# Two-layer graph attention network over a dense adjacency of 8192 nodes

A Trainium2 kernel in raw Bass, and a series of changes to it. Each change is traced through the code, then its result is given.

The fast program runs the five queues side by side, and named semaphores are what order them against each other. GpSimd gathers adjacency pieces into `NA` = 6 buffers, and the scalar engine turns each piece into edge bytes in `pack_bytes` while `accum_out` adds its edge count into `cnt`. The vector engine turns the bytes, forms a weight tile for each of `T` = 64 blocks in a ring of `RING` = 4, and the tensor engine sums these tiles against `h_all`, whose column `F` yields the row sums. In layer 0 `scales` makes `inv`, the edge count over the row sum, and `scaled` applies it to the sums in PSUM before the residual is added. `judge` collects a verdict in `path`, which selects whether the general program recomputes the result.

## The inputs

The reference program's inputs, by name, type and shape:

~~~text
x: float32 [8192, 128]
adj: int32 [8192, 8192]
L0_gnn_W: float32 [128, 128]
L0_gnn_a: float32 [256, 1]
L1_gnn_W: float32 [128, 128]
L1_gnn_a: float32 [256, 1]
~~~

## The kernel

This version passes the check below. Parts that the changes do not touch are left out, as marked.

~~~python
from contextlib import ExitStack
import concourse.bass as bass
from concourse import mybir
ALU = mybir.AluOpType
ACT = mybir.ActivationFunctionType
AX = mybir.AxisListType
F32 = mybir.dt.float32
BF16 = mybir.dt.bfloat16
U8 = mybir.dt.uint8
U16 = mybir.dt.uint16
I32 = mybir.dt.int32
N = 8192
F = 128
P = 128
T = N // P
FZ = F + 1
HZ = F + 3
ALPHA = 0.2
THR = 1e-4
EPS = 1e-5
CH = 2048
NC = N // CH
SLOTS = 2
BP = P // 4
ADJS = 3
ACCS = 3
UJ = 8
U = T // UJ
UC = U // NC
Q = 16
QT = T // Q
QN = QT * P
XP = 8
XQ = 4
UN = 6
LEAD = 4
LOOPS = (T - LEAD) // UN
G = 8
GW = G * P
NG = T // G
BK = 4
HALVES = 2
COLS = 2
LC = N // BK // COLS
CT = T // COLS
SBT = 8
SUBS = CT // SBT
NSUB = T // SBT
PIECES = HALVES * BK * BK
ORDER = [3, 0, 1, 2, 4, 5, 6, 7]
KEPT = COLS * ORDER[0]
PASSES = list(range(NG * COLS)) + [KEPT + 1] + [COLS * g + c for g in ORDER[1:] for c in range(COLS)]
NA = 6
ER = 5
RING = 4
FOLDS = 8
CB = CH // P
STEEP = 200.0
FAST_SPREAD = 85.0
SHIFT = 30.0
MARGIN = 0.01
SMALL = 1e-30
NEVER = 1e30
def kernel_program(nc, x, adj, W0, a0, W1, a1, out):
    ctx = ExitStack()
    def sb(name, shape, dt=F32):
        return ctx.enter_context(nc.sbuf_tensor(name, shape, dt))
    def ps(name, cols):
        return ctx.enter_context(nc.psum_tensor(name, [P, cols], F32))
    sems = {}
    def sem(name):
        if name not in sems:
            sems[name] = ctx.enter_context(nc.semaphore(name))
        return sems[name]
    with ctx:
        arena = sb("arena", [P, 5 * N])
        def part(start, size):
            return arena[:, start:start + size]
# ... lines 79 to 93 left out
        WT = sb("WT", [P, P])[:]
# ... lines 95 to 107 left out
        quarter_counts = sb("quarter_counts", [P, BK, G])
        inv = sb("inv", [P, G])
        fl = sb("fl", [P, G])
        mean_row = sb("mean_row", [P, F])
        sd_col = sb("sd_col", [P, T, 3])
        D_col = sb("D_col", [P, T])
        rho_col = sb("rho_col", [P, T])
        r_col = sb("r_col", [P, T])
        low_exp = sb("low_exp", [P, 2])
        at_risk = sb("at_risk", [P, T])
        path = sb("path", [P, 1], I32)
        lin = sb("lin", [P, T])
        top = sb("top", [P, 1])
        low = sb("low", [P, 1])
        base = sb("base", [P, 1])
        exp_bias = sb("exp_bias", [P, 3])
        flag = sb("flag", [P, 3])
        z_part = sb("z_part", [P, SLOTS, NC])
        cnt_part = sb("cnt_part", [P, SLOTS, NC])
        v_part = sb("v_part", [P, NC])
        v_top = sb("v_top", [P, 4])
# ... lines 129 to 131 left out
        theta = sb("theta", [P, UN])
        scale = sb("scale", [P, UN])
        empty = sb("empty", [P, UN])
        x_res = rows_of[:, 0:ACCS, :]
# ... lines 136 to 141 left out
        def bank(i, banks=1):
            return psum[:, i * 512:(i + banks) * 512]
# ... lines 144 to 146 left out
        x_mid = nc.dram_tensor("x_mid", [N, F], F32, kind="Internal").ap()
        h_mid = nc.dram_tensor("h_mid", [N, F], F32, kind="Internal").ap()
        r_mid = nc.dram_tensor("r_mid", [1, N], F32, kind="Internal").ap()
        h1_mid = nc.dram_tensor("h1_mid", [NG - 1, P, GW], F32, kind="Internal").ap()
        d_mid = nc.dram_tensor("d_mid", [1, N], F32, kind="Internal").ap()
        edgesT = nc.dram_tensor("edgesT", [SUBS, P, SBT * GW], U8, kind="Internal").ap()
# ... lines 153 to 189 left out
        extreme_spread = sem(p + "extreme_spread")
        lin_ready = sem(p + "lin_ready")
        r_ready = sem(p + "r_ready")
        exps_ready = sem(p + "exps_ready")
        diag_ready = sem(p + "diag_ready")
        r_spread = sem(p + "r_spread")
        r_turned = sem(p + "r_turned")
        rows_ready = sem(p + "rows_ready")
        r_stored = sem(p + "r_stored")
        r_loaded = [sem(p + f"r_loaded{i}") for i in range(3)]
        mean_ready = sem(p + "mean_ready")
        mean_done = sem(p + "mean_done")
        risk_ready = sem(p + "risk_ready")
        risk_spread = sem(p + "risk_spread")
        chain = sem(p + "vector_chain")
        links = [0]
        edges_loaded = sem(p + "edges_loaded")
        h_folded = sem(p + "h_folded")
        formed = sem(p + "formed")
# ... lines 209 to 233 left out
        TP = T // XP
        def tiles(ap):
            return ap.rearrange("p (t f) -> p t f", t=G)
        def eight_of(ap, i):
            return ap.rearrange("(g p t) f -> g p t f", g=NG, p=P)[i]
        def quarters(ap, i):
            c, t = divmod(i * TP, CT)
            four = ap.rearrange("(c b t j) f -> c b j t f", c=COLS, b=BK, j=BP)
            return [(slice(b * BP, (b + 1) * BP), four[c, b, :, t:t + TP, :]) for b in range(BK)]
        def part_of(layer, i):
            return slice(i * TP, (i + 1) * TP)
        def zT_ps(layer, i):
            return bank(2 * (i % 2) if layer == 0 else 4 * (i % 2), 2)
        def h_ps(layer, i, half):
            b = 4 + 2 * half if layer == 0 else 4 * (i % 2) + 2 * (1 - half)
            return bank(b, 2).rearrange("p (t c) -> p t c", c=256)[:, :, 0:HZ]
        def half_of(i, half):
            return slice(i * TP + half * TP // 2, i * TP + (half + 1) * TP // 2)
# ... lines 252 to 256 left out
        def acc_tile(g, k):
            b = bank(g % 2 * (G // 2) + k // 2)
            return b[:, k % 2 * 256:k % 2 * 256 + FZ]
        def sums_of(g):
            four = bank(g % 2 * (G // 2), G // 2).rearrange("p (k c) -> p k c", c=256)
            return four[:, :, F]
        def counts_at(g):
            return bank(g % 2 * (G // 2))[:, 160:160 + G]
        def r_of(layer, g):
            row = g if layer == 0 else ORDER[g]
            r = r_ps if g == 0 else r_row[:, row * GW:(row + 1) * GW]
            return r.rearrange("p (k n) -> p k n", k=BK)
        def piece(n):
            g, c = divmod(PASSES[n // PIECES], COLS)
            r = n % PIECES
            h, k, a = r // (BK * BK), r // BK % BK, r % BK
            return g, c, h, k, a
        def load_piece(pool, n):
            g, c, h, k, a = piece(n)
            if n >= NA:
                pool.wait_ge(masked, n - NA + 1)
            column = ((g * G + 2 * k + h) * BK + a) * COLS + c
            pool.indirect_dma_start(adj_in[n % NA], None, adj_pieces,
                                    bass.IndirectOffsetOnAxis(ap=piece_rows[:, column:column + 1], axis=0))\
                .then_inc(adj_in_loaded[n % NA], 16)
        def mask_piece(act, n):
            g, c, h, k, a = piece(n)
            act.wait_ge(adj_in_loaded[n % NA], 16 * (n // NA + 1))
            if n >= PIECES and k == 0 and a == 0:
                act.wait_ge(turned, turn_number(n // PIECES - 1, h, SUBS - 1))
            into = cnt[g % 2][:, a, 2 * k + h, c:c + 1] if n < NG * COLS * PIECES else None
            nc.scalar.activation(pack_bytes[h][:, k, a], adj_in[n % NA], ACT.Sigmoid, bias=half_step[:, 0:1], scale=STEEP,
                                 accum_out=into).then_inc(masked, 1)
        def turn_number(turn, h, s):
            return turn * HALVES * SUBS + h * SUBS + s + 1
        def place(turn, s):
            return (turn if turn < NG * COLS else turn + 1) * SUBS + s
        def slot(place):
            return place % ER
        def turn_edges(dve, turn, h, s):
            at = place(turn, s)
# ... lines 298 to 304 left out
        def pool_fast(pool):
            steps = [0]
            def step(ins):
                steps[0] += 1
                ins.then_inc(index_made, 1)
                pool.wait_ge(index_made, steps[0])
# ... lines 311 to 322 left out
            indices(0, 0, G)
            pool.wait_ge(x_loaded[XP // 2 - 1], 16 * BK)
            for n in range(len(PASSES) * PIECES):
                load_piece(pool, n)
                if n == 2:
                    pool.wait_ge(x_loaded[XP - 1], 16 * BK)
                if n == PIECES + PIECES // 2:
                    indices(0, G, CT)
                    indices(1, 0, CT)
        def load_x(eng, i, which):
            for q, block in quarters(x, i)[2 * which:2 * which + 2]:
                eng.dma_start(x_all[q, part_of(0, i), :], block).then_inc(x_loaded[i], 16)
        def sync_fast(sp):
            def load_weights(layer, W_in, a_in):
                sp.dma_start(W_exts[layer][:, 0:F], W_in).then_inc(w_loaded[layer], 16)
                sp.dma_start(a_threes[layer][:, 0:1], a_in[0:F, :]).then_inc(w_loaded[layer], 16)
                sp.dma_start(a_threes[layer][:, 1:2], a_in[F:2 * F, :]).then_inc(w_loaded[layer], 16)
            def store_kept(s):
                sp.wait_ge(turned, turn_number(KEPT, HALVES - 1, s))
                sp.dma_start(edgesT[s], edge_blocks[:, slot(place(KEPT, s))]).then_inc(edges_stored, 16)
            def load_kept(s):
                at = NG * NSUB + s
                sp.wait_ge(formed, (at - ER + 1) * SBT)
                sp.dma_start(edge_blocks[:, slot(at)], edgesT[s]).then_inc(edges_loaded, 16)
            def store_x(g):
                sp.wait_ge(out_ready, g + 1)
                sp.dma_start(eight_of(x_mid, g), tiles(ye)).then_inc(x_stored, 16)
            def load_xr(g):
                if g >= 1:
                    sp.wait_ge(z_turned[1], g)
                for q, block in quarters(x, g):
                    sp.dma_start(tiles(xr)[q], block).then_inc(xr_loaded, 16)
            def store_h1(i):
                sp.wait_ge(h_kept[1], 2 * (i + 1))
                sp.dma_start(h1_mid[i], ye).then_inc(h1_stored, 16)
            def store_r(layer):
                sp.wait_ge(rows_ready, layer + 1)
                sp.dma_start(r_mid.rearrange("o (t p) -> (o t) p", p=P), r_rows[0:T, :]).then_inc(r_stored, 16)
                sp.wait_ge(r_stored, 16 * (layer + 1))
            def load_r(i, c):
                sp.dma_start(r_row[:, c], r_mid[:, c].partition_broadcast(P)).then_inc(r_loaded[i], 16)
            load_weights(0, W0, a0)
            for i in range(XP):
                load_x(sp, i, 0)
                if i == 3:
                    load_weights(1, W1, a1)
            store_r(0)
            load_r(0, slice(GW, 3 * GW))
            load_xr(0)
            sp.wait_ge(formed, T // 2)
            load_r(1, slice(3 * GW, N))
            for g in range(1, NG):
                store_x(g - 1)
                load_xr(g)
                store_h1(g - 1)
                if g == KEPT // COLS - 1:
                    for s in range(SUBS):
                        store_kept(s)
            def store_out(g):
                sp.wait_ge(acc_read, NG + g + 1)
                for q, block in quarters(out, ORDER[g]):
                    sp.dma_start(block, tiles(xo)[q]).then_inc(out_stored, 16)
            def load_residual(g):
                if g >= 1:
                    sp.wait_ge(acc_read, NG + g)
                sp.dma_start(tiles(xr), eight_of(x_mid, ORDER[g])).then_inc(res_loaded, 16)
            sp.wait_ge(edges_stored, 16 * SUBS)
            for s in range(SUBS):
                load_kept(s)
            sp.wait_ge(h1_stored, 16 * (NG - 1))
            sp.wait_ge(hr_ready, NG)
            sp.wait_ge(summed, NG * T)
            for i in range(NG - 1):
                sp.dma_start(h_all[:, part_of(1, i), 0:F], h1_mid[i].rearrange("p (t f) -> p t f", f=F))\
                    .then_inc(h1_loaded, 16)
            store_x(NG - 1)
            store_r(1)
            load_r(2, slice(0, N))
            sp.wait_ge(x_stored, 16 * NG)
            sp.wait_ge(z_turned[1], NG)
            for g in range(NG):
                load_residual(g)
                if g >= 1:
                    store_out(g - 1)
            store_out(NG - 1)
            sp.wait_ge(out_stored, 16 * BK * NG)
        def scalar_fast(act):
            def deviation(layer, no, c):
                act.wait_ge(var_ready[layer], no + 1)
                nc.scalar.activation(std[:, c], var[:, c], ACT.Sqrt).then_inc(std_ready[layer], 1)
            def keep_first_zT(i):
                act.wait_ge(z_turned[0], i + 1)
                if i >= 2:
                    act.wait_ge(h_done[0], 2 * (i - 1))
                nc.scalar.activation(zTs[i % 2], zT_ps(0, i), ACT.Relu).then_inc(zT_ready[0], 1)
            def keep_zT(i):
                act.wait_ge(z_turned[1], i + 1)
                nc.scalar.activation(yy, zT_ps(1, i), ACT.Relu, accum_out=z_sums[:, i:i + 1])\
                    .then_inc(zT_ready[1], 1)
            def keep_h(i):
                if i < NG - 1:
                    act.wait_ge(x_stored, 16 * (i + 1))
                for half in range(2):
                    act.wait_ge(h_done[1], 2 * i + half + 1)
                    ps = h_ps(1, i, half)
                    nc.scalar.activation(sd_next[:, half_of(i, half), :], ps[:, :, F:F + 3], ACT.Identity)\
                        .then_inc(sd_kept, 1)
                    into = tiles(ye)[:, half * TP // 2:(half + 1) * TP // 2, :] if i < NG - 1 \
                        else h_all[:, half_of(i, half), 0:F]
                    nc.scalar.activation(into, ps[:, :, 0:F], ACT.Identity).then_inc(h_kept[1], 1)
            def elu(g):
                act.wait_ge(acc_read, g + 1)
                if g >= 1:
                    act.wait_ge(h1_stored, 16 * g)
                nc.scalar.activation(ye, yy, ACT.Relu, scale=-1.0).then_inc(y_neg_ready, 1)
                act.wait_ge(y_neg_ready, g + 1)
                nc.scalar.activation(ye, ye, ACT.Exp, scale=-1.0).then_inc(y_exp_ready, 1)
            def make_hr(g):
                act.wait_ge(h_folded, g + 1)
                if g >= 1:
                    act.wait_ge(acc_read, g)
                for t in range(G):
                    b = g * G + t
                    last = nc.scalar.activation(tiles(hr)[:, t, :], h_all[:, b, 0:F], ACT.Identity,
                                                scale=D_inv[:, b:b + 1])
                last.then_inc(hr_ready, 1)
            def exps(layer):
                d = sds[layer][:, :, 1]
                act.wait_ge(lin_ready, layer + 1)
                nc.scalar.activation(r_col[:], lin[:], ACT.Exp, scale=ALPHA - 1.0).then_inc(r_ready, 1)
                nc.scalar.activation(D_col[:], d, ACT.Exp, scale=ALPHA, bias=exp_bias[:, 0:1])
                nc.scalar.activation(rho_col[:], d, ACT.Exp, scale=1.0 - ALPHA, bias=exp_bias[:, 1:2])\
                    .then_inc(exps_ready, 1)
                if layer == 0:
                    nc.scalar.activation(D_inv[:], d, ACT.Exp, scale=-ALPHA, bias=exp_bias[:, 2:3])
                    nc.scalar.activation(low_exp[:, 0:1], low[:], ACT.Exp, scale=ALPHA, bias=exp_bias[:, 0:1])
                    nc.scalar.activation(low_exp[:, 1:2], low[:], ACT.Exp, scale=1.0 - ALPHA, bias=exp_bias[:, 1:2])
            zT_at = {3: 0, 4: 1, 7: 2, 8: 3}
            for i in range(XP):
                load_x(act, i, 1)
            act.wait_ge(set_up, 1)
            deviation(0, 0, slice(0, T // 2))
            for i in range(PIECES):
                if i == 6:
                    deviation(0, 1, slice(T // 2, T))
                if i in zT_at:
                    keep_first_zT(zT_at[i])
                if i == PIECES - 2:
                    exps(0)
                mask_piece(act, i)
            for s in range(1, NG * COLS + 1):
                for i in range(PIECES):
                    if s % COLS == 0 and i == 8:
                        make_hr(s // COLS - 1)
                    if s % COLS == 0 and s >= 4 and i == 18:
                        deviation(1, s // COLS - 2, part_of(1, s // COLS - 2))
                    if s % COLS == 0 and s >= 4 and i == 29:
                        keep_zT(s // COLS - 2)
                    mask_piece(act, s * PIECES + i)
                    if s % COLS == 0 and s >= 4 and i == PIECES - 1:
                        keep_h(s // COLS - 2)
                    if s % COLS == 1 and s >= 3 and i == BK * BK:
                        elu((s - 3) // COLS)
            elu(NG - 1)
            deviation(1, NG - 1, part_of(1, NG - 1))
            keep_zT(NG - 1)
            keep_h(NG - 1)
            exps(1)
            for n in range((NG * COLS + 1) * PIECES, len(PASSES) * PIECES):
                mask_piece(act, n)
        def tensor_fast(pe):
            def join_counts(g):
                pe.wait_ge(quartered, g + 1)
                for a in range(BK):
                    last = nc.tensor.matmul(counts_at(g), rows_of[:, a, :], quarter_counts[:, a, :],
                                            start=False, stop=(a == BK - 1), skip_group_check=True)
                last.then_inc(counted, 1)
            def turn_W(layer):
                pe.wait_ge(w_loaded[layer], 48)
                if layer == 1:
                    pe.wait_ge(WT_ready, 1)
                nc.tensor.transpose(bank(6)[:, 0:P], W_exts[layer][:, 0:F], ident[:]).then_inc(W_turned, 1)
            def join_Wa(layer):
                pe.wait_ge(WT_ready, layer + 1)
                if layer == 1:
                    pe.wait_ge(W_ext_ready, 1)
                nc.tensor.matmul(bank(7)[:, 0:3], WT, a_threes[layer][:], start=True, stop=True).then_inc(Wa_done, 1)
# ... lines 510 to 528 left out
            def spread(layer):
# ... lines 530 to 538 left out
                last.then_inc(r_spread, 1)
                nc.tensor.transpose(rT_ps[0:T, 0:P], r_col[:], ident[:]).then_inc(r_turned, 1)
            def sum_tiles(layer, g):
                for j in range(T):
                    m = (layer * NG + g) * T + j
                    if j == 0 and layer * NG + g >= 2:
                        pe.wait_ge(acc_read, layer * NG + g - 1)
                        pe.wait_ge(h_kept[1], 2 * (g - 1) if layer == 0 else 2 * NG)
                    if g == 0 and j % (T // FOLDS) == 0:
                        pe.wait_ge(h_folded, layer * FOLDS + j // (T // FOLDS) + 1)
# ... lines 549 to 587 left out
        def vector_fast(dve):
            def link(ins):
                links[0] += 1
                ins.then_inc(chain, 1)
                dve.wait_ge(chain, links[0])
            def keep_WT(layer):
                dve.wait_ge(W_turned, layer + 1)
                nc.vector.tensor_copy(WT, bank(6)[:, 0:P]).then_inc(WT_ready, 1)
                dve.wait_ge(Wa_done, layer + 1)
                nc.vector.tensor_copy(W_exts[layer][:, F:F + 3], bank(7)[:, 0:3]).then_inc(W_ext_ready, 1)
            def statistics(source, i):
                for t in range(TP):
                    last = nc.vector.bn_stats(st[:, i * TP + t, :], source[:, t, :])
                return last
# ... lines 602 to 624 left out
            def x_part(i):
                return x_all[:, part_of(0, i), :]
            def first_statistics(i):
                dve.wait_ge(x_loaded[i], 16 * BK)
                return statistics(x_part(i), i)
            def keep_zT(i):
                dve.wait_ge(z_turned[0], i + 1)
                if i >= 2:
                    dve.wait_ge(h_done[0], 2 * (i - 1))
                nc.vector.tensor_scalar(zTs[i % 2], zT_ps(0, i), 0.0, None, ALU.max).then_inc(zT_ready[0], 1)
            def keep_h(i):
                for half in range(2):
                    dve.wait_ge(h_done[0], 2 * i + half + 1)
                    nc.vector.tensor_copy(h_all[:, half_of(i, half), :], h_ps(0, i, half)).then_inc(h_kept[0], 1)
            def extreme_values(layer):
# ... lines 640 to 647 left out
                if layer == 0:
                    nc.vector.tensor_scalar(invalid[:], sd[:, :, 2], 0.0, None, ALU.is_equal)
                else:
                    nc.vector.tensor_scalar(invalid[:], d, 0.0, None, ALU.mult)
                link(nc.vector.tensor_reduce(extremes[:, 1:2], d, AX.X, ALU.min))
                nc.vector.tensor_scalar(extremes[:, 1:2], extremes[:, 1:2], -1.0, None, ALU.mult)
                nc.vector.tensor_reduce(extremes[:, 2:3], invalid[:], AX.X, ALU.max).then_inc(extremes_ready, 1)
                dve.wait_ge(extremes_turned, layer + 1)
                link(nc.vector.tensor_reduce(extreme[0:3, :], spread_ps[0:3, 0:P], AX.X, ALU.max))
                nc.vector.tensor_scalar(extreme_diag[0:3, :], ident[0:3, 0:3], extreme[0:3, 0:1], None, ALU.mult)\
                    .then_inc(extreme_ready, 1)
                dve.wait_ge(extreme_spread, layer + 1)
                nc.vector.tensor_copy(top[:], spread_ps[:, P:P + 1])
                nc.vector.tensor_copy(flag[:, 1:2], spread_ps[:, P + 2:P + 3])
                link(nc.vector.tensor_scalar(low[:], spread_ps[:, P + 1:P + 2], -1.0, None, ALU.mult))
                nc.vector.tensor_scalar(exp_bias[:, 0:1], top[:], -ALPHA, SHIFT, ALU.mult, ALU.add)
                nc.vector.tensor_scalar(exp_bias[:, 1:2], top[:], ALPHA - 1.0, None, ALU.mult)
                if layer == 0:
                    nc.vector.tensor_scalar(exp_bias[:, 2:3], top[:], ALPHA, -SHIFT, ALU.mult, ALU.add)
                nc.vector.tensor_scalar(lin[:], sd[:, :, 0], top[:, 0:1], 0.0, ALU.add, ALU.max)\
                    .then_inc(lin_ready, 1)
            def diagonals(layer):
                first = 0 if layer == 0 else ORDER[0]
                dve.wait_ge(r_ready, layer + 1)
                nc.vector.tensor_tensor(r_diag.rearrange("p (t m) -> p t m", m=P),
                                        ident[:].rearrange("p (o m) -> p o m", o=1).to_broadcast([P, G, P]),
                                        r_col[:, first * G:(first + 1) * G].rearrange("p (t o) -> p t o", o=1).to_broadcast([P, G, P]),
                                        ALU.mult).then_inc(diag_ready, 1)
            def keep_rows(layer):
                dve.wait_ge(r_turned, layer + 1)
                if layer == 1:
                    dve.wait_ge(r_stored, 16)
                nc.vector.tensor_copy(r_rows[0:T, :], rT_ps[0:T, 0:P]).then_inc(rows_ready, 1)
            def judge(layer):
                link(nc.vector.tensor_tensor(flag[:, 2:3], top[:], low[:], ALU.subtract))
                link(nc.vector.tensor_scalar(flag[:, 2:3], flag[:, 2:3], FAST_SPREAD, None, ALU.is_gt))
                if layer == 0:
                    link(nc.vector.tensor_tensor(verdict[:], flag[:, 2:3], flag[:, 1:2], ALU.max))
                else:
                    link(nc.vector.tensor_tensor(flag[:, 2:3], flag[:, 2:3], flag[:, 1:2], ALU.max))
                    link(nc.vector.tensor_tensor(verdict[:], verdict[:], flag[:, 2:3], ALU.max))
                    dve.wait_ge(risk_spread, 1)
                    link(nc.vector.tensor_scalar(flag[:, 1:2], risk_ps[:, 0:1], 0.0, None, ALU.is_gt))
                    link(nc.vector.tensor_tensor(verdict[:], verdict[:], flag[:, 1:2], ALU.max))
                    nc.vector.tensor_copy(path[:], verdict[:])
            def fold(layer, i):
                D = D_col[:].rearrange("p (t o) -> p t o", o=1)
                if i == 0:
                    nc.vector.tensor_copy(h_all[:, :, F:FZ], D)
                c = slice(i * T // FOLDS, (i + 1) * T // FOLDS)
                nc.vector.tensor_tensor(h_all[:, c, 0:F], h_all[:, c, 0:F], D[:, c].to_broadcast([P, T // FOLDS, F]),
                                        ALU.mult).then_inc(h_folded, 1)
            def scales(g):
                mine = slice(g * G, (g + 1) * G)
                nc.vector.tensor_scalar(fl[:], r_col[:, mine], low_exp[:, 1:2], low_exp[:, 0:1], ALU.max, ALU.mult)
                dve.wait_ge(summed, (g + 1) * T)
                link(nc.vector.tensor_scalar(inv[:], sums_of(g), SMALL, None, ALU.max))
                nc.vector.scalar_tensor_tensor(at_risk[:, mine], sums_of(g), THR * 1.001, fl[:], ALU.mult, ALU.is_gt)
                link(nc.vector.reciprocal(inv[:], inv[:]))
                dve.wait_ge(counted, g + 1)
                link(nc.vector.tensor_tensor(inv[:], inv[:], counts_at(g), ALU.mult))
                dve.wait_ge(hr_ready, g + 1)
                if g >= 1:
                    dve.wait_ge(h_done[1], 2 * g)
            def scaled(g, k):
                cols = slice(k * F, (k + 1) * F)
                return nc.vector.scalar_tensor_tensor(yy[:, cols], acc_tile(g, k)[:, 0:F], inv[:, k:k + 1],
                                                      hr[:, cols], ALU.mult, ALU.add)
            def finish_0(g, step):
                if step == 0:
# ... lines 718 to 759 left out
            def form_tiles(layer, g, between):
                for j in range(T):
# ... lines 762 to 770 left out
                    nc.vector.scalar_tensor_tensor(wTs[m % RING].rearrange("p (k n) -> p k n", k=BK), r_of(layer, g),
                                                   rho_col[:, j:j + 1], edge_bytes[:, slot(m // SBT), j % SBT],
                                                   ALU.max, ALU.mult).then_inc(formed, 1)
                    between(j)
            def fold_next(layer, g, j):
                if g == 0 and j % (T // FOLDS) == 0 and j < T - T // FOLDS:
                    fold(layer, j // (T // FOLDS) + 1)
            def turn_next(layer, g, j):
                chunk = (layer * NG + g) * COLS + j // CT + 1
                turn = chunk if layer == 0 else chunk - 1
                if j % CT in turn_at and chunk != NG * COLS and turn < len(PASSES):
                    h, s = turn_at[j % CT]
                    at = place(turn, s)
                    if at >= ER:
                        dve.wait_ge(formed, (at - ER + 1) * SBT)
                    turn_edges(dve, turn, h, s)
            turn_at = {15: (0, 0), 17: (0, 1), 19: (0, 2), 24: (0, 3), 25: (1, 0), 27: (1, 1), 29: (1, 2), 31: (1, 3)}
            turn_late = {1: (1, 1), 3: (1, 2), 5: (1, 3)}
            finish_at = {5: 0, 7: 1, 9: 2, 34: 3, 36: 4, 37: 5, 44: 6, 45: 7, 46: 8}
            nc.vector.memset(half_step[:], -STEEP / 2)
            nc.vector.memset(a_threes[0][:, 2:3], 1.0)
            nc.vector.memset(a_threes[1][:, 2:3], 1.0)
            nc.vector.memset(ones[:], 1.0).then_inc(set_up, 1)
            link(nc.vector.memset(rows_of[:], 0.0))
            dve.wait_ge(ident_made, 2)
            link(nc.vector.tensor_reduce(one_each[:], ident[:].rearrange("p (b i) -> p i b", b=BK), AX.X, ALU.add))
            for a in range(BK):
                nc.vector.tensor_copy(rows_of[:, a, a * BP:(a + 1) * BP], one_each[:])
            keep_WT(0)
            for i in range(XP // 2):
                last = first_statistics(i)
            link(last)
            variance(0, slice(0, T // 2))
            first_statistics(4)
            inverse(0, 0, slice(0, T // 2))
            normalise(0, 0, x_part(0), x_part(0))
            normalise(0, 1, x_part(1), x_part(1))
# ... lines 808 to 833 left out
            keep_h(7)
            extreme_values(0)
            diagonals(0)
            dve.wait_ge(exps_ready, 1)
            fold(0, 0)
            turn_edges(dve, 0, 1, 0)
            dve.wait_ge(r_spread, 1)
            for g in range(NG):
                if g in (1, 3):
                    dve.wait_ge(r_loaded[g // 2], 16)
                def between(j):
                    fold_next(0, g, j)
                    if g == 0 and j == 0:
                        keep_rows(0)
                    if g == 0 and j == 2:
                        judge(0)
                    if g == 0 and j in turn_late:
                        turn_edges(dve, 0, *turn_late[j])
                    if g >= 1 and j in finish_at:
                        finish_0(g - 1, finish_at[j])
                    turn_next(0, g, j)
                    if j == 38:
                        nc.vector.tensor_reduce(quarter_counts[:], cnt[g % 2][:], AX.X, ALU.add).then_inc(quartered, 1)
# ... lines 857 to 859 left out
            extreme_values(1)
            diagonals(1)
            dve.wait_ge(exps_ready, 2)
            dve.wait_ge(h1_loaded, 16 * (NG - 1))
            dve.wait_ge(h_kept[1], 2 * NG)
            fold(1, 0)
            dve.wait_ge(r_spread, 2)
            for g in range(NG):
                if g == 1:
                    dve.wait_ge(r_loaded[2], 16)
                def between(j):
                    fold_next(1, g, j)
                    if g == 0 and j == 0:
                        keep_rows(1)
                    if g == 0 and j == 2:
                        nc.vector.tensor_reduce(flag[:, 0:1], at_risk[:], AX.X, ALU.max).then_inc(risk_ready, 1)
                        link(nc.vector.tensor_reduce(z_sum_all, z_sums[:], AX.X, ALU.add))
                        nc.vector.tensor_scalar(mean_cols, ones[:], z_sum_all, 1.0 / N, ALU.mult, ALU.mult)\
                            .then_inc(mean_ready, 1)
                    if g == 0 and j == 12:
                        dve.wait_ge(mean_done, 1)
                        nc.vector.tensor_copy(mean_row[:], mean_ps[:, 0:F])
                        judge(1)
                    if g >= 1 and j == 3:
                        finish_1(g - 1)
                    turn_next(1, g, j)
# ... lines 886 to 890 left out
                def _(sp):
                    sync_fast(sp)
                @block.scalar
                def _(act):
                    scalar_fast(act)
                @block.tensor
                def _(pe):
                    tensor_fast(pe)
                @block.vector
                def _(dve):
                    vector_fast(dve)
                @block.gpsimd
                def _(pool):
                    pool_fast(pool)
        def general_prepare(layer, x_in, W_in, a_in):
# ... lines 906 to 917 left out
            WT = part(at, P)
# ... lines 919 to 936 left out
            def wait(eng, sm, per_layer, value):
                eng.wait_ge(sm, layer * per_layer + value)
# ... lines 939 to 963 left out
            TQ = T // XQ
            def sync_rows(sp):
# ... lines 966 to 968 left out
                for i in range(XQ):
                    c = slice(i * TQ, (i + 1) * TQ)
                    sp.dma_start(x_all[:, c, :], x_view[:, c, :]).then_inc(x_loaded[i], 16)
                if first:
                    for q in range(Q):
# ... lines 974 to 981 left out
            def vector_rows(dve):
                links = [0]
                def link(ins):
                    links[0] += 1
                    ins.then_inc(chain, 1)
                    dve.wait_ge(chain, links[0])
                def variance(i):
                    wait(dve, x_loaded[i], 16, 16)
                    c = slice(i * TQ, (i + 1) * TQ)
                    for t in range(i * TQ, (i + 1) * TQ):
# ... lines 992 to 1010 left out
                def normalise(q):
                    for t in range(q * QT, (q + 1) * QT):
                        last = nc.vector.tensor_scalar(hn[:, t, :], x_all[:, t, :], mean[:, t:t + 1],
                                                       rstd[:, t:t + 1], ALU.subtract, ALU.mult)
                    last.then_inc(hn_ready, 1)
# ... lines 1016 to 1034 left out
                nc.vector.tensor_scalar(extremes[:, 1:2], extremes[:, 1:2], -1.0, None, ALU.mult)
                nc.vector.tensor_reduce(extremes[:, 2:3], invalid, AX.X, ALU.max).then_inc(extremes_ready, 1)
                nc.vector.scalar_tensor_tensor(d_valid, invalid, -NEVER, d, ALU.mult, ALU.add)\
                    .then_inc(d_valid_ready, 1)
# ... lines 1039 to 1055 left out
            def scalar_rows(act):
                def deviation(i):
                    c = slice(i * TQ, (i + 1) * TQ)
                    wait(act, var_ready, XQ, i + 1)
                    nc.scalar.activation(std[:, c], var[:, c], ACT.Sqrt).then_inc(std_ready, 1)
                def keep(q):
                    tiles = slice(q * QT, (q + 1) * QT)
# ... lines 1063 to 1114 left out
            def pool_rows(pool):
                pass
            return sync_rows, scalar_rows, tensor_rows, vector_rows, pool_rows
        def general_path(layer, x_in, x_to):
# ... lines 1119 to 1122 left out
            LK = 2 * NC
# ... lines 1124 to 1145 left out
            SHIFT_LINKS = 4
            TILE_LINKS = SHIFT_LINKS + (3 if first else 1)
            FINISH_LINKS = 3
            RES = 32 if first else 16
# ... lines 1150 to 1153 left out
            def chunk(c):
                return slice(c * CH, (c + 1) * CH)
# ... lines 1156 to 1163 left out
            def wait(eng, sm, it, per_step, value):
                if value > 0:
                    eng.wait_ge(sm, it * (UN * per_step) + value)
            def runs(st, lag):
                return 0 <= st - lag < T
            def wait_adj(eng, it, st, i):
                no = st * LK + i
                eng.wait_ge(adj_loaded[no % ADJS], it * (UN * LK // ADJS * 16) + (no // ADJS + 1) * 16)
            def wait_slot(eng, it, st, c):
                wait(eng, turned, it, U, (st - SLOTS) * U + (c + 1) * UC if st >= SLOTS else 0)
            def wait_moved(eng, it, st, u):
                if u < 0:
                    st, u = st - 1, u + U
                wait(eng, by_act, it, U, (st - 1) * U + u + 1 if st >= 1 else 0)
            def sync_rows(sp):
                def step(it, st):
                    for i in range(LK):
# ... lines 1181 to 1189 left out
                        if i == 3 and runs(st, 1):
# ... lines 1191 to 1193 left out
                            if first:
                                sp.dma_start(h_res[:, b], h_view[it * UN + (st - 1)]).then_inc(res_loaded[b], 16)
                sp.dma_start(d_row, d_mid.partition_broadcast(P)).then_inc(d_loaded, 16)
                if first:
                    sp.dma_start(h_all[:, :, 0:F], h_mid.rearrange("(t p) f -> p t f", p=P)).then_inc(h_restored, 16)
# ... lines 1199 to 1201 left out
            def scalar_rows(act):
                def move_unit(it, st, u):
                    if runs(st, 1):
                        wait(act, turned, it, U, (st - 1) * U + u + 1)
                        wait(act, summed, it, U, (st - 1) * U + u - 1)
                        nc.scalar.activation(wT[u % 2], turn[u % 2], ACT.Identity)\
                            .then_inc(by_act, 1)
                def step(it, st):
                    for c in range(NC):
                        for u in range(c * UC, (c + 1) * UC):
                            move_unit(it, st, u)
                        if first and c == 1 and runs(st, 2):
                            wait(act, acc_read, it, 1, st - 1)
                            wait(act, rest_link, it, 2, (st - 3) * 2 + 1)
                            nc.scalar.activation(y_exp[:], y[:], ACT.Relu, scale=-1.0).then_inc(y_neg_ready, 1)
                            wait(act, y_neg_ready, it, 1, st - 1)
                            nc.scalar.activation(y_exp[:], y_exp[:], ACT.Exp, scale=-1.0).then_inc(y_exp_ready, 1)
                    if runs(st, 0):
                        wait(act, m_ready, it, 1, st + 1)
# ... lines 1221 to 1249 left out
                def step(it, st):
                    if runs(st, 1):
                        for u in range(U + 1):
                            if u < U:
                                turn_unit(it, st, u)
                            if u >= 1:
                                sum_unit(it, st, u - 1)
# ... lines 1257 to 1259 left out
            def vector_rows(dve):
                def link(ins, sm, it, per_step, value):
                    ins.then_inc(sm, 1)
                    wait(dve, sm, it, per_step, value)
                def tlink(ins, it, st, i):
                    link(ins, tile_link, it, TILE_LINKS, st * TILE_LINKS + i)
                def flink(ins, it, st, i):
                    link(ins, finish_link, it, FINISH_LINKS, (st - 2) * FINISH_LINKS + i)
                def probe(it, st, c):
# ... lines 1269 to 1273 left out
                    wait(dve, adj_used, it, LK, st * LK + c + 1)
                    nc.vector.tensor_reduce(v_part[:, c:c + 1], w, AX.X, ALU.max).then_inc(probe_link, 1)
                    wait(dve, probe_link, it, NC, st * NC + c + 1)
                    nc.vector.tensor_scalar(w, w, 0.0, None, ALU.is_gt, ALU.add,
# ... lines 1278 to 1289 left out
                def lrelu(it, st, c):
                    w = weights[st % SLOTS][:, chunk(c)]
                    nc.vector.tensor_scalar(w, d_row[:, chunk(c)], sd_col[:, bass.ds(it * UN + st, 1), 0], None,
                                            ALU.add).then_inc(lrelu_link, 1)
                    wait(dve, lrelu_link, it, NC, st * NC + c + 1)
                    nc.vector.scalar_tensor_tensor(w, w, ALPHA, w, ALU.mult, ALU.max).then_inc(lrelu_done, 1)
                def mask(it, st, c):
                    w = weights[st % SLOTS][:, chunk(c)]
# ... lines 1298 to 1314 left out
                def threshold(it, st, c):
                    w = weights[st % SLOTS][:, chunk(c)]
                    nc.vector.scalar_tensor_tensor(w, w, theta[:, st % UN:st % UN + 1], w, ALU.is_ge, ALU.mult)\
                        .then_inc(thresholded, 1)
# ... lines 1319 to 1371 left out
                dve.wait_ge(d_loaded, 16)
                nc.vector.tensor_scalar(row2, d_row, base[:, 0:1], 0.0, ALU.subtract, ALU.max).then_inc(row_link, 1)
                dve.wait_ge(row_link, 1)
                steps(dve, step)
            def pool_rows(pool):
                pass
            return sync_rows, scalar_rows, tensor_rows, vector_rows, pool_rows
        def wait_in(eng, sm, it, per_group, value):
            if value > 0:
                eng.wait_ge(sm, it * (2 * per_group) + value)
# ... lines 1382 to 1411 left out
                def _(sp):
                    if_flagged(sp, 0)
                @block.scalar
                def _(act):
                    if_flagged(act, 1)
                @block.tensor
                def _(pe):
                    if_flagged(pe, 2)
                @block.vector
                def _(dve):
                    if_flagged(dve, 3)
                @block.gpsimd
                def _(pool):
                    if_flagged(pool, 4)
        fast_program()
        general_program()
_INS = ['x', 'adj', 'L0_gnn_W', 'L0_gnn_a', 'L1_gnn_W', 'L1_gnn_a']
_OUTS = [((8192, 128), 'float32')]
def kernel(**inputs):
# ... lines 1431 to 1436 left out
    for name in _INS:
        a = _np.ascontiguousarray(inputs[name])
        arrays[f"in_{name}_dram"] = a
        args.append(nc.dram_tensor(f"in_{name}_dram", a.shape, _mybir.dt.from_np(a.dtype), kind="ExternalInput").ap())
    for i, (shape, dtype) in enumerate(_OUTS):
        dt = _mybir.dt.from_np(_np.dtype(dtype))
        args.append(nc.dram_tensor(f"out_{i}_dram", shape, dt, kind="ExternalOutput").ap())
# ... lines 1444 to 1448 left out
~~~

## The check

Each version is built for the chip and then run in the instruction-level simulator with its race detector on. The run must end, and the outputs must be finite and agree with the reference within bounds. A version can fail by a data race (a PSUM bank conflict among them), a semaphore race, a deadlock, NaN or inf, wrong values, a read of memory that it has not written, or a refusal by the build. The simulator fills memory that was never written with NaN and refuses most reads of bytes that still belong to an earlier tile.

## Change 1, to the kernel above

~~~diff
--- before.py
+++ after.py
@@ -285,7 +285,7 @@
             if n >= PIECES and k == 0 and a == 0:
                 act.wait_ge(turned, turn_number(n // PIECES - 1, h, SUBS - 1))
             into = cnt[g % 2][:, a, 2 * k + h, c:c + 1] if n < NG * COLS * PIECES else None
-            nc.scalar.activation(pack_bytes[h][:, k, a], adj_in[n % NA], ACT.Sigmoid, bias=half_step[:, 0:1], scale=STEEP,
+            nc.scalar.activation(pack_bytes[h][:, k, a], adj_in[n % NA], ACT.Sign, bias=half_step[:, 0:1], scale=STEEP,
                                  accum_out=into).then_inc(masked, 1)
         def turn_number(turn, h, s):
             return turn * HALVES * SUBS + h * SUBS + s + 1
@@ -701,7 +701,7 @@
                 mine = slice(g * G, (g + 1) * G)
                 nc.vector.tensor_scalar(fl[:], r_col[:, mine], low_exp[:, 1:2], low_exp[:, 0:1], ALU.max, ALU.mult)
                 dve.wait_ge(summed, (g + 1) * T)
-                link(nc.vector.tensor_scalar(inv[:], sums_of(g), SMALL, None, ALU.max))
+                link(nc.vector.tensor_scalar(inv[:], sums_of(g), SMALL, 2.0, ALU.max, ALU.mult))
                 nc.vector.scalar_tensor_tensor(at_risk[:, mine], sums_of(g), THR * 1.001, fl[:], ALU.mult, ALU.is_gt)
                 link(nc.vector.reciprocal(inv[:], inv[:]))
                 dve.wait_ge(counted, g + 1)
~~~

The mask in `mask_piece` is computed with `ACT.Sign` instead of `ACT.Sigmoid`, at the same scale and bias, and `scales` doubles the clamped row sum before the reciprocal. Two things are to be checked: whether `pack_bytes` still holds 1 for an edge and 0 otherwise, and whether `inv` ends as the edge count over the row sum, given what `accum_out` now adds into `cnt`.

`half_step` is set to `-STEEP / 2`, which is -100, and the activation keeps `scale=STEEP`. An adjacency value of 1 arrives at `ACT.Sign` as 100 and a value of 0 as -100, so the results are 1 and -1. The byte store keeps 1 and clamps -1 at 0, so `pack_bytes` still holds 1 for an edge and 0 otherwise.

The accumulator does not see the clamped byte. The Trainium skill, page "ScalarE activation tables: per-element evaluation and per-set limits", states that it adds the fp32 results. The `N` = 8192 entries of a row reach `counts_at(g)` through two columns of `cnt` and the four partitions that `rows_of` joins. A row with E edges therefore gives E - (N - E) = 2E - N.

With row sum S the new line makes 2S, and the reciprocal makes 1/(2S). The untouched `tensor_tensor` multiplies by 2E - N and yields E/S - 4096/S. The factor of two cancels and the offset `N` does not, so `scaled` applies a wrong `inv` to every row.

Verdict: it gives wrong values.

Result: the version gave wrong values.

~~~text
output 0 (8192, 128): relative error 1.183e+02 (under 2e-2 is asked for); farthest at (2896, 29): 12357.9580078125 for 0.5012550354003906
~~~

## Change 2, to the kernel above

~~~diff
--- before.py
+++ after.py
@@ -285,7 +285,7 @@
             if n >= PIECES and k == 0 and a == 0:
                 act.wait_ge(turned, turn_number(n // PIECES - 1, h, SUBS - 1))
             into = cnt[g % 2][:, a, 2 * k + h, c:c + 1] if n < NG * COLS * PIECES else None
-            nc.scalar.activation(pack_bytes[h][:, k, a], adj_in[n % NA], ACT.Sigmoid, bias=half_step[:, 0:1], scale=STEEP,
+            nc.scalar.activation(pack_bytes[h][:, k, a], adj_in[n % NA], ACT.Sign, bias=half_step[:, 0:1],
                                  accum_out=into).then_inc(masked, 1)
         def turn_number(turn, h, s):
             return turn * HALVES * SUBS + h * SUBS + s + 1
~~~

The activation in `mask_piece` becomes `ACT.Sign` without the `scale=STEEP` argument, while the `half_step` bias and the code of `scales` stay as they are. Two things are to be checked: whether `half_step` lies between the two values that `adj_in` takes at the new scale, and whether the totals that reach `counts_at(g)` through `cnt` are the edge counts that `scales` multiplies by.

`nc.vector.memset(half_step[:], -STEEP / 2)` writes -100. Without `scale=STEEP` the activation's argument is the adjacency value minus 100, which is -100 for a 0 and -99 for a 1. Both are negative, so `ACT.Sign` returns -1 for every entry. The step no longer lies between the two values, and the byte store clamps each -1 at 0: `pack_bytes` holds no edge at all.

`accum_out` adds the fp32 results, so each of a row's `N` = 8192 entries contributes -1. After `quarter_counts` and `join_counts`, `counts_at(g)` is -8192 in every row, whatever its edge count.

The weight tiles are a maximum multiplied by `edge_bytes`, so they are all 0, and so are `acc_tile` and `sums_of(g)`. `scales` clamps the sum to `SMALL` = 1e-30, inverts it to 1e30 and multiplies by -8192, which is finite in fp32. `scaled` then computes 0 times that plus `hr`. The attention term is gone from layer 0. The test for `at_risk` compares 0 with `fl` and raises no flag, so the wrong values stand.

Verdict: it gives wrong values.

Result: the version gave wrong values.

~~~text
output 0 (8192, 128): relative error 9.711e-01 (under 2e-2 is asked for); farthest at (5595, 101): 3.5907466411590576 for 93.70671844482422
~~~

## Change 3, to the kernel above

~~~diff
--- before.py
+++ after.py
@@ -705,7 +705,7 @@
                 nc.vector.scalar_tensor_tensor(at_risk[:, mine], sums_of(g), THR * 1.001, fl[:], ALU.mult, ALU.is_gt)
                 link(nc.vector.reciprocal(inv[:], inv[:]))
                 dve.wait_ge(counted, g + 1)
-                link(nc.vector.tensor_tensor(inv[:], inv[:], counts_at(g), ALU.mult))
+                link(nc.vector.scalar_tensor_tensor(inv[:], counts_at(g), float(N), inv[:], ALU.add, ALU.mult))
                 dve.wait_ge(hr_ready, g + 1)
                 if g >= 1:
                     dve.wait_ge(h_done[1], 2 * g)
~~~

The last step of `inv` in `scales` becomes a `scalar_tensor_tensor` that adds `float(N)` to `counts_at(g)` before multiplying by the reciprocal. Two things are to be checked: whether `counts_at(g)` plus `N` is the factor that each row's `inv` needs, given what `mask_piece` accumulates into `cnt`, and whether the in-place write of `inv` is ordered after the reciprocal and before `scaled` reads it.

`mask_piece` still runs `ACT.Sigmoid` with scale 200 and bias -100, so an entry of 1 gives 1 and an entry of 0 gives 0 to within a negligible tail. `accum_out` adds these into `cnt`, `quarter_counts` adds the two columns, and `join_counts` adds four partitions per row. `counts_at(g)` is therefore E, the row's edge count. The row needs E/S, with S its clamped row sum. The new instruction forms E + 8192 and multiplies that by 1/S. The term 8192/S belongs to no part of the formula, and since E is at most `N` = 8192, every `inv` is at least twice what it should be.

The order is intact. `link(nc.vector.reciprocal(inv[:], inv[:]))` increments `chain` and waits for it, then `dve.wait_ge(counted, g + 1)` covers the PSUM operand, and the in-place write is itself linked, so `scaled` reads `inv` after it has finished. The instruction has one PSUM tensor input, `counts_at(g)`. The write is well ordered and carries the wrong factor, so the outputs disagree with the reference.

Verdict: it gives wrong values.

Result: the version gave wrong values.

~~~text
output 0 (8192, 128): relative error 2.382e+02 (under 2e-2 is asked for); farthest at (5586, 2): 19978.203125 for 68.07686614990234
~~~

## Change 4, to the kernel above

~~~diff
--- before.py
+++ after.py
@@ -285,7 +285,7 @@
             if n >= PIECES and k == 0 and a == 0:
                 act.wait_ge(turned, turn_number(n // PIECES - 1, h, SUBS - 1))
             into = cnt[g % 2][:, a, 2 * k + h, c:c + 1] if n < NG * COLS * PIECES else None
-            nc.scalar.activation(pack_bytes[h][:, k, a], adj_in[n % NA], ACT.Sigmoid, bias=half_step[:, 0:1], scale=STEEP,
+            nc.scalar.activation(pack_bytes[h][:, k, a], adj_in[n % NA], ACT.Sign, bias=half_step[:, 0:1], scale=STEEP,
                                  accum_out=into).then_inc(masked, 1)
         def turn_number(turn, h, s):
             return turn * HALVES * SUBS + h * SUBS + s + 1
@@ -705,7 +705,7 @@
                 nc.vector.scalar_tensor_tensor(at_risk[:, mine], sums_of(g), THR * 1.001, fl[:], ALU.mult, ALU.is_gt)
                 link(nc.vector.reciprocal(inv[:], inv[:]))
                 dve.wait_ge(counted, g + 1)
-                link(nc.vector.tensor_tensor(inv[:], inv[:], counts_at(g), ALU.mult))
+                link(nc.vector.scalar_tensor_tensor(inv[:], counts_at(g), float(N), inv[:], ALU.add, ALU.mult))
                 dve.wait_ge(hr_ready, g + 1)
                 if g >= 1:
                     dve.wait_ge(h_done[1], 2 * g)
~~~

The mask in `mask_piece` uses `ACT.Sign` at the same scale and bias, and `scales` adds `float(N)` to `counts_at(g)` before multiplying it into `inv`. Two things are to be checked: whether `pack_bytes` holds the same edge bytes as under `ACT.Sigmoid`, and whether the count plus `N`, times the reciprocal of `sums_of(g)`, equals the edge count over the row sum.

With `scale=STEEP` and `half_step` at -100, `ACT.Sign` sees 100 for an entry of 1 and -100 for an entry of 0. It returns 1 and -1, and the unsigned byte store clamps -1 at 0. The bytes in `pack_bytes` are those of the sigmoid, so the weight tiles and `sums_of(g)` keep their values.

The total in `cnt` is taken from the results ahead of that clamp. Each edge adds 1 and each of the other N - E entries adds -1, so after `join_counts` a row of `counts_at(g)` holds 2E - N. Adding `float(N)` removes the offset exactly, since the totals are integers of at most 8192 in magnitude, and leaves 2E.

The other operand is `inv`, which the unchanged line `link(nc.vector.tensor_scalar(inv[:], sums_of(g), SMALL, None, ALU.max))` and the reciprocal make 1/S. The product is 2E/S, twice the edge count over the row sum. `scaled` multiplies `acc_tile(g, k)` by it, so the attention term of every row with edges enters layer 0's output doubled, beside a residual `hr` that is not.

Verdict: it gives wrong values.

Result: the version gave wrong values.

~~~text
output 0 (8192, 128): relative error 9.676e-01 (under 2e-2 is asked for); farthest at (5595, 101): 183.59866333007812 for 93.70671844482422
~~~

## Change 5, to the kernel above

~~~diff
--- before.py
+++ after.py
@@ -55,7 +55,7 @@
 RING = 4
 FOLDS = 8
 CB = CH // P
-STEEP = 200.0
+HALF = 0.5
 FAST_SPREAD = 85.0
 SHIFT = 30.0
 MARGIN = 0.01
@@ -116,6 +116,7 @@
         low_exp = sb("low_exp", [P, 2])
         at_risk = sb("at_risk", [P, T])
         path = sb("path", [P, 1], I32)
+        warm = sb("warm", [P, 1])
         lin = sb("lin", [P, T])
         top = sb("top", [P, 1])
         low = sb("low", [P, 1])
@@ -285,7 +286,7 @@
             if n >= PIECES and k == 0 and a == 0:
                 act.wait_ge(turned, turn_number(n // PIECES - 1, h, SUBS - 1))
             into = cnt[g % 2][:, a, 2 * k + h, c:c + 1] if n < NG * COLS * PIECES else None
-            nc.scalar.activation(pack_bytes[h][:, k, a], adj_in[n % NA], ACT.Sigmoid, bias=half_step[:, 0:1], scale=STEEP,
+            nc.scalar.activation(pack_bytes[h][:, k, a], adj_in[n % NA], ACT.Sign, bias=half_step[:, 0:1],
                                  accum_out=into).then_inc(masked, 1)
         def turn_number(turn, h, s):
             return turn * HALVES * SUBS + h * SUBS + s + 1
@@ -410,6 +411,8 @@
             def deviation(layer, no, c):
                 act.wait_ge(var_ready[layer], no + 1)
                 nc.scalar.activation(std[:, c], var[:, c], ACT.Sqrt).then_inc(std_ready[layer], 1)
+            def call(function):
+                nc.scalar.activation(warm[:], ones[:, 0:1], function)
             def keep_first_zT(i):
                 act.wait_ge(z_turned[0], i + 1)
                 if i >= 2:
@@ -461,10 +464,12 @@
             for i in range(XP):
                 load_x(act, i, 1)
             act.wait_ge(set_up, 1)
+            call(ACT.Sqrt)
             deviation(0, 0, slice(0, T // 2))
             for i in range(PIECES):
                 if i == 6:
                     deviation(0, 1, slice(T // 2, T))
+                    call(ACT.Exp)
                 if i in zT_at:
                     keep_first_zT(zT_at[i])
                 if i == PIECES - 2:
@@ -484,7 +489,9 @@
                     if s % COLS == 1 and s >= 3 and i == BK * BK:
                         elu((s - 3) // COLS)
             elu(NG - 1)
+            call(ACT.Sqrt)
             deviation(1, NG - 1, part_of(1, NG - 1))
+            call(ACT.Exp)
             keep_zT(NG - 1)
             keep_h(NG - 1)
             exps(1)
@@ -701,11 +708,11 @@
                 mine = slice(g * G, (g + 1) * G)
                 nc.vector.tensor_scalar(fl[:], r_col[:, mine], low_exp[:, 1:2], low_exp[:, 0:1], ALU.max, ALU.mult)
                 dve.wait_ge(summed, (g + 1) * T)
-                link(nc.vector.tensor_scalar(inv[:], sums_of(g), SMALL, None, ALU.max))
+                link(nc.vector.tensor_scalar(inv[:], sums_of(g), SMALL, 1.0 / HALF, ALU.max, ALU.mult))
                 nc.vector.scalar_tensor_tensor(at_risk[:, mine], sums_of(g), THR * 1.001, fl[:], ALU.mult, ALU.is_gt)
                 link(nc.vector.reciprocal(inv[:], inv[:]))
                 dve.wait_ge(counted, g + 1)
-                link(nc.vector.tensor_tensor(inv[:], inv[:], counts_at(g), ALU.mult))
+                link(nc.vector.scalar_tensor_tensor(inv[:], counts_at(g), float(N), inv[:], ALU.add, ALU.mult))
                 dve.wait_ge(hr_ready, g + 1)
                 if g >= 1:
                     dve.wait_ge(h_done[1], 2 * g)
@@ -787,7 +794,7 @@
             turn_at = {15: (0, 0), 17: (0, 1), 19: (0, 2), 24: (0, 3), 25: (1, 0), 27: (1, 1), 29: (1, 2), 31: (1, 3)}
             turn_late = {1: (1, 1), 3: (1, 2), 5: (1, 3)}
             finish_at = {5: 0, 7: 1, 9: 2, 34: 3, 36: 4, 37: 5, 44: 6, 45: 7, 46: 8}
-            nc.vector.memset(half_step[:], -STEEP / 2)
+            nc.vector.memset(half_step[:], -HALF)
             nc.vector.memset(a_threes[0][:, 2:3], 1.0)
             nc.vector.memset(a_threes[1][:, 2:3], 1.0)
             nc.vector.memset(ones[:], 1.0).then_inc(set_up, 1)
~~~

The mask becomes an unscaled `ACT.Sign` with bias `-HALF`, `scales` rescales `inv` to match, and `call` issues small Sqrt and Exp activations into the one-column `warm`. Two things are to be checked: whether the successive writes of `warm` are ordered as the race detector requires, and whether `pack_bytes` and `inv` keep the edge bytes and the edge count over the row sum.

`call` writes all of the one-column `warm`, and its activation carries no increment. After `elu(NG - 1)` the scalar program issues `call(ACT.Sqrt)`, `deviation(1, NG - 1, part_of(1, NG - 1))` and `call(ACT.Exp)`. To order the two writes, the engine would have to wait for something that follows the Sqrt's completion. The only wait between them is on `var_ready[1]`, inside `deviation` and ahead of its activation. Nothing the scalar engine issued from the Sqrt up to that wait signals anyone, and `std_ready[1]`, incremented afterwards, is not awaited before the Exp. The Exp's write of `warm` is thus unordered against the Sqrt's, which is a data race on the same bytes. No line reads `warm`, so a chip would come to no harm; the detector's rule is what is broken.

The arithmetic holds. Entries minus 0.5 give `ACT.Sign` results of 1 and -1, and the bytes clamp to 1 and 0. The count is 2E - N, so adding `float(N)` gives 2E, and `1.0 / HALF` makes the divisor 2S. Their quotient is E/S.

Verdict: it fails with a data race.

Result: the version failed with a data race.

~~~text
RaceCondition: Single-core race (core 0)
WRITE(warm) without proper synchronization with prior op WRITE(warm) which is Activation instruction #697, but this WRITE is only synchronized with Activation instructions through #696.
Prior Instruction I-1595 : ACT Activation out=[dt.float32@warm_set:[[1, 128], [1, 1]]] in=[dt.float32@ones_set:[[128, 128], [1, 1]], 0, 1, 0] func=ActivationFunctionType.Sqrt 
Current Instruction I-1598 : ACT Activation out=[dt.float32@warm_set:[[1, 128], [1, 1]]] in=[dt.float32@ones_set:[[128, 128], [1, 1]], 0, 1, 0] func=ActivationFunctionType.Exp 
~~~

## Change 6, to the kernel above

~~~diff
--- before.py
+++ after.py
@@ -701,7 +701,7 @@
                 mine = slice(g * G, (g + 1) * G)
                 nc.vector.tensor_scalar(fl[:], r_col[:, mine], low_exp[:, 1:2], low_exp[:, 0:1], ALU.max, ALU.mult)
                 dve.wait_ge(summed, (g + 1) * T)
-                link(nc.vector.tensor_scalar(inv[:], sums_of(g), SMALL, None, ALU.max))
+                link(nc.vector.tensor_scalar(inv[:], sums_of(g), SMALL, 2.0, ALU.max, ALU.mult))
                 nc.vector.scalar_tensor_tensor(at_risk[:, mine], sums_of(g), THR * 1.001, fl[:], ALU.mult, ALU.is_gt)
                 link(nc.vector.reciprocal(inv[:], inv[:]))
                 dve.wait_ge(counted, g + 1)
~~~

The clamped row sum in `scales` is multiplied by 2.0 in the same instruction, ahead of the reciprocal that forms `inv`. Two things are to be checked: whether `inv` is still the edge count over the row sum when `counts_at(g)` is multiplied in, and whether the test that writes `at_risk` still compares the row sum itself with `fl`.

`mask_piece` is unchanged, so its sigmoid gives 1 for an edge and 0 otherwise, and `counts_at(g)` holds the edge count E of each row. The edited `tensor_scalar` applies two operations in order: the maximum of the row sum S and `SMALL`, then the product with 2.0. It stores 2S in `inv`. The reciprocal turns that into 1/(2S), and `link(nc.vector.tensor_tensor(inv[:], inv[:], counts_at(g), ALU.mult))` makes E/(2S). Nothing on the count's side is doubled, so `inv` ends at half of the edge count over the row sum.

The instruction that writes `at_risk[:, mine]` takes `sums_of(g)` straight from PSUM as its first input, multiplies it by `THR * 1.001` and compares the product with `fl`. It does not read `inv`, and the doubling is written only to `inv`, so that test still judges the row sum itself and its flags are unchanged.

The fault is the first place. `scaled` multiplies each `acc_tile(g, k)` by the halved `inv` and adds `hr` at full size, so layer 0's attention term is half of what the reference has.

Verdict: it gives wrong values.

Result: the version gave wrong values.

~~~text
output 0 (8192, 128): relative error 4.840e-01 (under 2e-2 is asked for); farthest at (5595, 101): 48.80870819091797 for 93.70671844482422
~~~

## Change 7, to the kernel above

~~~diff
--- before.py
+++ after.py
@@ -662,16 +662,13 @@
                 link(nc.vector.tensor_scalar(low[:], spread_ps[:, P + 1:P + 2], -1.0, None, ALU.mult))
                 nc.vector.tensor_scalar(exp_bias[:, 0:1], top[:], -ALPHA, SHIFT, ALU.mult, ALU.add)
                 nc.vector.tensor_scalar(exp_bias[:, 1:2], top[:], ALPHA - 1.0, None, ALU.mult)
-                if layer == 0:
-                    nc.vector.tensor_scalar(exp_bias[:, 2:3], top[:], ALPHA, -SHIFT, ALU.mult, ALU.add)
                 nc.vector.tensor_scalar(lin[:], sd[:, :, 0], top[:, 0:1], 0.0, ALU.add, ALU.max)\
                     .then_inc(lin_ready, 1)
             def diagonals(layer):
-                first = 0 if layer == 0 else ORDER[0]
                 dve.wait_ge(r_ready, layer + 1)
                 nc.vector.tensor_tensor(r_diag.rearrange("p (t m) -> p t m", m=P),
                                         ident[:].rearrange("p (o m) -> p o m", o=1).to_broadcast([P, G, P]),
-                                        r_col[:, first * G:(first + 1) * G].rearrange("p (t o) -> p t o", o=1).to_broadcast([P, G, P]),
+                                        r_col[:, 0:G].rearrange("p (t o) -> p t o", o=1).to_broadcast([P, G, P]),
                                         ALU.mult).then_inc(diag_ready, 1)
             def keep_rows(layer):
                 dve.wait_ge(r_turned, layer + 1)
@@ -692,6 +689,8 @@
                     nc.vector.tensor_copy(path[:], verdict[:])
             def fold(layer, i):
                 D = D_col[:].rearrange("p (t o) -> p t o", o=1)
+                if layer == 0:
+                    dve.wait_ge(x_loaded[i], 16 * BK + 16)
                 if i == 0:
                     nc.vector.tensor_copy(h_all[:, :, F:FZ], D)
                 c = slice(i * T // FOLDS, (i + 1) * T // FOLDS)
~~~

The layer-0 write of `exp_bias[:, 2:3]` is removed, `diagonals` takes `r_col[:, 0:G]` in both layers, and `fold` waits in layer 0 for `x_loaded[i]` at `16 * BK + 16`. Two things are to be checked: whether `exp_bias[:, 2:3]` is written before `exps` reads it for `D_inv`, and whether the increments of `x_loaded[i]` reach the count `fold` awaits.

`exp_bias` is its own tensor of three columns. `extreme_values` still writes columns 0 and 1, and the removed line was the one that wrote column 2. In `exps(0)` the scalar engine waits for `lin_ready`, computes `r_col`, `D_col` and `rho_col`, and then issues `nc.scalar.activation(D_inv[:], d, ACT.Exp, scale=-ALPHA, bias=exp_bias[:, 2:3])`. That bias is read without ever having been written, which the simulator refuses.

The count in `fold` is a second fault. `quarters` returns `BK` = 4 blocks; `load_x` issues two of them from the sync queue and two from the scalar queue, each adding 16. `x_loaded[i]` ends at 64, while the new wait asks for 16 * 4 + 16 = 80 and would never pass. It is met later: it blocks only the vector engine, after `exps_ready`, and the `D_inv` activation follows that increment's owner on the scalar queue with no wait between.

`r_col[:, 0:G]` in layer 1 is a third fault, since that layer's first group is `ORDER[0]` = 3, but the program stops in layer 0.

Verdict: it reads memory that it has not written, or goes out of bounds.

Result: the version read memory that it had not written, or went out of bounds.

~~~text
RuntimeError: Attempt to read data for sbuf tensor exp_bias (id: 51) accessed memory that's uninitialized
~~~
